# A change to a kernel

A Trainium2 kernel in raw Bass. Each change is traced through the code before it is run; then its result is given, and at the end why.

## The inputs

From the reference program:

~~~python
kernel_name = 'mk_xattn_ffn_d2_seqx_r4_8068d3'
~~~

The reference program's inputs, by name, type and shape:

~~~text
x: float32 [4, 512, 256]
ctx_1024: float32 [4, 512, 256]
mask_Bx1xSxS2_ik1: int32 [4, 1, 512, 512]
L0_xattn_wq: float32 [256, 256]
L0_xattn_bq: float32 [256]
L0_xattn_wk: float32 [256, 256]
L0_xattn_bk: float32 [256]
L0_xattn_wv: float32 [256, 256]
L0_xattn_bv: float32 [256]
L0_xattn_wo: float32 [256, 256]
L0_xattn_bo: float32 [256]
L0_xattn_pos_bias: float32 [512, 512]
L0_xattn_gamma: float32 [256]
L0_xattn_beta: float32 [256]
L0_xattn_w1: float32 [256, 1024]
L0_xattn_b1: float32 [1024]
L0_xattn_w2: float32 [1024, 256]
L0_xattn_b2: float32 [256]
L0_ffn_router_w: float32 [256, 64]
L0_ffn_router_b: float32 [64]
L0_ffn_w1: float32 [64, 256, 64]
L0_ffn_b1: float32 [64, 64]
L0_ffn_w2: float32 [64, 64, 256]
L0_ffn_b2: float32 [64, 256]
L0_ffn_sw1: float32 [2, 256, 512]
L0_ffn_sb1: float32 [2, 512]
L0_ffn_sw2: float32 [2, 512, 256]
L0_ffn_sb2: float32 [2, 256]
L1_xattn_Wq: float32 [256, 256]
L1_xattn_bq: float32 [256]
L1_xattn_Wk: float32 [256, 256]
L1_xattn_bk: float32 [256]
L1_xattn_Wv: float32 [256, 256]
L1_xattn_bv: float32 [256]
L1_xattn_Wo: float32 [256, 256]
L1_xattn_bo: float32 [256]
L1_ffn_w1: float32 [1024, 256]
L1_ffn_b1: float32 [1024]
L1_ffn_w2: float32 [256, 1024]
L1_ffn_b2: float32 [256]
~~~

## The kernel

This version passes the check below. Parts that the changes do not touch are left out, as marked.

~~~python
from contextlib import ExitStack, contextmanager
import concourse.bass as bass
from concourse import mybir
F32 = mybir.dt.float32
FR = mybir.dt.float32r
BF16 = mybir.dt.bfloat16
I32 = mybir.dt.int32
ALU = mybir.AluOpType
ACT = mybir.ActivationFunctionType
AX = mybir.AxisListType
ds = bass.ds
P = 128
B, T, D, H = 4, 512, 256, 1024
C = D // P
NT = B * T // P
TT = T // P
HT = H // P
E, K_TOP, HE = 64, 8, 64
GR = E * HE // H
EG = E // GR
HEADS, HD = 16, 16
HPB = 4
BAND = 64
EPS = 1e-5
NEG = -(2.0 ** 100)
PASSES = ((0, 0), (1, 0), (0, 1))
class Shared:
    pass
class Chain:
    def __init__(self, eng, sem, start, per, passed=None):
        self.eng, self.sem, self.start, self.per, self.passed, self.k = eng, sem, start, per, passed, 0
    def inc(self, ins):
        self.k += 1
        ins.then_inc(self.sem, 1)
    def wait(self):
        self.eng.wait_ge(self.sem, self.start + self.k)
    def hold(self):
        self.wait()
        self.eng.sem_inc(self.passed, 1)
    def link(self, ins):
        self.inc(ins)
        self.wait()
    def end(self):
        assert self.k == self.per, (self.k, self.per)
def f(ap):
    return ap.bitcast(F32)
class Norm:
    def __init__(self, sb, sem, name):
        self.st6 = sb(name + "_st6", [P, TT, 6], F32)
        self.mv = sb(name + "_mv", [P, TT, 2], F32)
        self.var = sb(name + "_var", [P, TT], F32)
        self.rstd = sb(name + "_rstd", [P, TT], F32)
        self.stats = sem(name + "_stats")
        self.var_eps = sem(name + "_var_eps")
        self.root = sem(name + "_root")
        self.passed = sem("pool_passed")
def norm_stats(dve, nm, chain, src):
    for tt in range(TT):
        chain.inc(dve.bn_stats(nm.st6[:, tt, :], src(tt)))
    chain.hold()
    for tt in range(TT):
        dve.bn_aggr(nm.mv[:, tt, :], nm.st6[:, tt, :]).then_inc(nm.stats, 1)
def norm_apply(dve, nm, n, chain, src, dst):
    dve.wait_ge(nm.root, n + 1)
    for tt in range(TT):
        chain.inc(dve.tensor_scalar(dst(tt), src(tt), nm.mv[:, tt, 0:1], nm.rstd[:, tt:tt + 1],
                                    ALU.subtract, ALU.mult))
def norm_scaled(dve, nm, n, chain, src, mid, gamma, shift, dst):
    dve.wait_ge(nm.root, n + 1)
    for tt in range(TT):
        chain.inc(dve.scalar_tensor_tensor(out=mid(tt), in0=src(tt), scalar=nm.mv[:, tt, 0:1], in1=gamma,
                                           op0=ALU.subtract, op1=ALU.mult))
    chain.wait()
    for tt in range(TT):
        chain.inc(dve.scalar_tensor_tensor(out=dst(tt), in0=mid(tt), scalar=nm.rstd[:, tt:tt + 1], in1=shift(tt),
                                           op0=ALU.mult, op1=ALU.add))
def norm_pool(pool, nm, n, power):
    pool.wait_ge(nm.stats, n * TT + TT)
    pool.sem_inc(nm.passed, 1)
    pool.tensor_scalar(nm.var[:, :], nm.mv[:, :, 1], EPS, 0.0, ALU.add, ALU.add).then_inc(nm.var_eps, 1)
    pool.wait_ge(nm.var_eps, n + 1)
    pool.tensor_tensor(nm.rstd[:, :], nm.var[:, :], power[:, 0:TT], ALU.pow).then_inc(nm.root, 1)
class Turn:
    def __init__(self, sem, name, banks):
        self.banks = banks
        self.ready = sem(name + "_turn_in")
        self.turned = sem(name + "_turned")
        self.hi = sem(name + "_turn_hi")
        self.lo = sem(name + "_turn_lo")
def turn_pe(pe, tn, n, src, ident):
    pe.wait_ge(tn.ready, n + 1)
    for c in range(C):
        pe.wait_ge(tn.lo, n * C + c + 1)
        for tt in range(TT):
            last = pe.transpose(tn.banks[c][:, tt * P:(tt + 1) * P], src(tt)[:, c * P:(c + 1) * P], ident)
        last.then_inc(tn.turned, 1)
def turn_act(act, tn, n, hi):
    for c in range(C):
        act.wait_ge(tn.turned, n * C + c + 1)
        act.activation(hi(c), tn.banks[c][:, :], ACT.Copy).then_inc(tn.hi, 1)
def turn_dve(dve, tn, n, hi, lo):
    for c in range(C):
        dve.wait_ge(tn.hi, n * C + c + 1)
        dve.tensor_tensor(lo(c), tn.banks[c][:, :], f(hi(c)), ALU.subtract).then_inc(tn.lo, 1)
def products(pe, out, lhs, rhs, chunks=C, passes=PASSES, start=True, stop=True, skip=False):
    n, m = 0, chunks * len(passes)
    for c in range(chunks):
        for a, b in passes:
            last = pe.matmul(out, lhs(a, c), rhs(b, c), start=start and n == 0, stop=stop and n == m - 1,
                             skip_group_check=skip)
            n += 1
    return last
RING = 4
LAG = 2
class Mlp:
    def __init__(self, sb, ps, sem, name, groups, gated=0):
        self.groups, self.gated = groups, gated
        self.hid = [ps(f"{name}_hid{i}", [P, T], F32) for i in range(2)]
        self.y = [ps(f"{name}_y{i}", [P, 2 * D], F32) for i in range(2)]
        self.hs = sb(name + "_hs", [P, 2, T], F32)
        self.h = [sb(f"{name}_h{'hl'[i]}", [P, RING, T], FR) for i in range(2)]
# ... lines 122 to 139 left out
def mlp_stream(eng, m, step, batch_end=None):
    for s in range(LAG):
        step(Tile(0, 0, s, s == 0), Tile(0, 0, s - 1) if s else None, None)
    def batch(q, i, peeled):
# ... lines 144 to 155 left out
def mlp_pe(pe, m, weights, xt, new_group=None, p1=PASSES, p2=PASSES):
    pe.sem_inc(m.h_used, RING)
    def step(cur, _, back):
        if cur is not None:
# ... lines 160 to 163 left out
            w1 = weights(cur.q)[0]
            products(pe, m.hid[cur.t % 2][:, :], lambda a, c: w1(a, c, cur.t), x, passes=p1).then_inc(m.hid_ready, 1)
        if back is not None:
            t, w2 = back.t, weights(back.q)[1]
# ... lines 168 to 170 left out
            for tt in range(TT):
                last = products(pe, m.y[tt // 2][:, (tt % 2) * D:(tt % 2 + 1) * D],
# ... lines 173 to 176 left out
def mlp_act(act, m, func, bias, scale=None):
    act.sem_inc(m.activated, 2)
    def step(cur, prev, _):
        if cur is not None:
# ... lines 181 to 185 left out
            act.activation(m.hs[:, cur.t % 2, :], m.hid[cur.t % 2][:, :], func, bias=bias(cur),
                           scale=1.0 if scale is None else scale(cur)).then_inc(m.activated, 1)
# ... lines 188 to 192 left out
def mlp_dve(dve, m, add_y):
# ... lines 194 to 197 left out
    def low(prev):
        r = prev.t % RING
        src = m.ms[:, r, :] if prev.q < m.gated else m.hs[:, prev.t % 2, :]
        if prev.q < m.gated:
            dve.wait_ge(m.hi_gated, prev.n + 1)
        else:
            dve.wait_ge(m.hi_plain, prev.n + 1 - m.gated * B * HT)
        dve.tensor_tensor(m.h[1][:, r, :], src, f(m.h[0][:, r, :]), ALU.subtract).then_inc(m.split, 1)
# ... lines 206 to 221 left out
    def batch_end(q, i):
        dve.wait_ge(m.h_used, Tile(q, i, HT).n + RING)
        for j in range(2):
            last = add_y(q, i, j, m.y[j][:, :].rearrange("p (t d) -> p t d", d=D))
# ... lines 226 to 232 left out
    return sum(COLS[n] for n in names[:names.index(name)]) + j
def tile_of(buf, i):
    return lambda tt: buf[:, ds(i * TT + tt, 1), :].rearrange("p a d -> p (a d)")
def own(buf):
    return lambda tt: buf[:, tt, :]
def split_dma(sp, s, dst, srcs):
    for j, src in enumerate(srcs):
        sp.dma_start(dst[:, j], src.rearrange("(c p) n -> p c n", p=P)).then_inc(s, 16)
def build(nc, a, out):
    with ExitStack() as whole:
        def maker(stack):
            def sb(name, shape, dt):
                return stack.enter_context(nc.sbuf_tensor(name, shape, dt))
            def ps(name, shape, dt):
                return stack.enter_context(nc.psum_tensor(name, shape, dt))
            return sb, ps
        sems = {}
        def sem(name):
            if name not in sems:
                sems[name] = nc.alloc_semaphore(name=name)
            return sems[name]
        @contextmanager
        def own_semaphores():
            kept, before = dict(sems), nc.snapshot_sems()
            yield
            nc.clear_and_free_semaphores(nc.allocated_since(before))
            nc.all_engine_barrier()
            sems.clear()
            sems.update(kept)
        g = Shared()
        g.a, g.out, g.sem = a, out, sem
        sb, _ = maker(whole)
        g.x_res = sb("x_res", [P, NT, D], F32)
        g.ident = sb("ident", [P, P], F32)
        g.power = sb("power", [P, TT], F32)
# ... lines 268 to 272 left out
        g.w_split = sem("w_split")
        g.col = lambda name, j=0: g.cols[:, col_at(name, j):col_at(name, j) + 1]
        g.row = lambda name: g.rows[:, ROWS.index(name), :]
        g.xT_of = lambda i: (lambda q, c: g.xT[q][:, c, ds(i * T, T)])
        g.W1, g.W2 = [], []
        def group_buffers(stack, k):
            gsb, _ = maker(stack)
            g.W1.append([gsb(f"W1_{k}{p}", [P, C, H], FR) for p in "hl"])
            g.W2.append([gsb(f"W2_{k}{p}", [P, HT, D], FR) for p in "hl"])
        with ExitStack() as st:
            g.xT = [maker(st)[0](f"xT_{p}", [P, C, B * T], FR) for p in "hl"]
            group_buffers(st, 0)
            g.attn = maker(st)[0]("attn", [P, NT, D], F32)
            sem("pool_passed"), sem("dve_passed")
            with ExitStack() as st1, own_semaphores():
                aft_phase(nc, g, *maker(st1))
# ... lines 289 to 298 stand in the diff
            attention_phase(nc, g, *maker(st1))
        with ExitStack() as st1:
            sb1, ps1 = maker(st1)
            g.xT = [sb1(f"xF_{p}", [P, C, B * T], FR) for p in "hl"]
            g.S1 = sb1("S1", [P, C, H], FR)
            g.S2 = sb1("S2", [P, HT, D], FR)
            g.alpha1 = sb1("alpha1", [P, HT], F32)
            g.alpha2 = sb1("alpha2", [P, D], F32)
            with ExitStack() as st2:
                binary_phase(nc, g, *maker(st2))
            ffn1_phase(nc, g, sb1, ps1)
def group_dma(sp, g, k):
    if k:
        sp.wait_ge(g.w_split, 4 * k)
    name1, name2, at = (("w1_0", "w2_0", 0) if k == 0 else ("ew1", "ew2", (k - 1) * H) if k <= GR
                        else ("sw1", "sw2", 0) if k == GR + 1 else ("w1_1", "w2_1", 0))
    sp.dma_start(g.w_stage[:, 0, :].rearrange("p (c n) -> p c n", c=C),
                 g.a[name1][:, at:at + H].rearrange("(c p) n -> p c n", p=P)).then_inc(g.w_staged, 16)
    sp.dma_start(g.w_stage[:, 1, :].rearrange("p (t n) -> p t n", t=HT),
                 g.a[name2][at:at + H, :].rearrange("(t p) n -> p t n", p=P)).then_inc(g.w_staged, 16)
def group_split(pool, g, k):
    pool.wait_ge(g.w_staged, 32 * (k + 1))
    for j, w in enumerate((g.W1, g.W2)):
        hi, lo = (w[k % 2][q][:, :, :].rearrange("p a b -> p (a b)") for q in range(2))
        pool.tensor_copy(hi, g.w_stage[:, j, :]).then_inc(g.w_split, 1)
        pool.wait_ge(g.w_split, 4 * k + 2 * j + 1)
        pool.tensor_tensor(lo, g.w_stage[:, j, :], f(hi), ALU.subtract).then_inc(g.w_split, 1)
def group_weights(g, k):
    return (lambda q, c, t: g.W1[k % 2][q][:, c, t * P:(t + 1) * P]), (lambda q, t: g.W2[k % 2][q][:, t, :])
def aft_phase(nc, g, sb, ps):
    a, sem = g.a, g.sem
# ... lines 330 to 332 left out
    W = [sb(f"aft_w{p}", [P, 4, C, D], FR) for p in "hl"]
    pos = sb("aft_pos", [P, TT, T], F32)
    npm = sb("aft_npm", [P, TT], F32)
    ewT = [sb(f"aft_ewT{p}", [P, TT, T], FR) for p in "hl"]
    emb = sb("aft_emb", [P, TT, D], F32)
    embT = [sb(f"aft_embT{p}", [P, C, T], FR) for p in "hl"]
# ... lines 339 to 341 left out
    ekT = [sb(f"aft_ekT{p}", [P, TT, D], FR) for p in "hl"]
    ekvT = [sb(f"aft_ekvT{p}", [P, TT, D], FR) for p in "hl"]
    y, yT = ekv, embT
    z = pos[:, :, :].rearrange("p a b -> p (a b)")[:, 0:TT * D].rearrange("p (t d) -> p t d", d=D)
    TP = [ps(f"aft_tp{i}", [P, T], F32) for i in range(2)]
    KB = [ps(f"aft_k{i}", [P, T], F32) for i in range(2)]
    VB = [ps(f"aft_v{i}", [P, T], F32) for i in range(2)]
    QB = [ps(f"aft_q{i}", [P, T], F32) for i in range(2)]
    nm, tn = Norm(sb, sem, "aft"), Turn(sem, "aft", TP)
    s_x, s_w, s_pos, s_ctx = (sem("aft_" + n) for n in ("x_loaded", "w_loaded", "pos_loaded", "ctx_loaded"))
    s_wh, s_wl, s_rest = sem("aft_w_hi"), sem("aft_w_lo"), sem("aft_other_batches_loaded")
    s_band, s_npm, s_ew = sem("aft_band"), sem("aft_npm_done"), sem("aft_ew_done")
    s_ewt, s_ewh, s_ewl = sem("aft_ew_turned"), sem("aft_ew_hi"), sem("aft_ew_lo")
    s_c, s_pass = sem("aft_dve_chain"), sem("dve_passed")
# ... lines 356 to 359 left out
    PRE, PER, LAST = 16, 32, 17
    def n_emb(i):
        return 2 * i - 1
    def n_attn(i, last=False):
        return 2 * i + (1 if last else 2)
    with nc.Block() as block:
        @block.sync
        def _(sp):
# ... lines 368 to 379 left out
        def _(act):
# ... lines 381 to 392 left out
            def exponentials(i):
# ... lines 394 to 418 left out
        def _(pool):
# ... lines 420 to 434 left out
        def _(dve):
# ... lines 436 to 464 left out
            def main(i, ch, following):
                for src, dst, hi, lo in ((KB, ekT, s["ekTh"], s["ekTl"]), (VB, ekvT, s["ekvTh"], s["ekvTl"])):
                    for j in range(2):
                        dve.wait_ge(hi, 2 * i + j + 1)
                        dve.tensor_tensor(dst[1][:, 2 * j:2 * j + 2, :], src[j][:, :].rearrange("p (t d) -> p t d", d=D),
                                          f(dst[0][:, 2 * j:2 * j + 2, :]), ALU.subtract).then_inc(lo, 1)
# ... lines 471 to 473 left out
                for c in range(C):
# ... lines 475 to 477 left out
                    ch.inc(dve.reciprocal(sg[:, c, :], sg[:, c, :]))
                ch.wait()
                for c in range(C):
                    dve.wait_ge(s["num"], 2 * i + c + 1)
                    dve.tensor_tensor(y[:, c, :], KB[c][:, :], sg[:, c, :], ALU.mult).then_inc(s["y"], 1)
                if following:
                    emb_norm(i + 1, n_emb(i + 1), ch)
                for c in range(C):
                    dve.wait_ge(s["yh"], 2 * i + c + 1)
                    dve.tensor_tensor(yT[1][:, c, :], y[:, c, :], f(yT[0][:, c, :]), ALU.subtract).then_inc(s["yl"], 1)
            def attention(i, ch):
                dve.wait_ge(s["attn"], i + 1)
                for j in range(2):
                    dve.tensor_tensor(z[:, 2 * j:2 * j + 2, :], QB[j][:, :].rearrange("p (t d) -> p t d", d=D),
                                      g.attn[:, ds(i * TT + 2 * j, 2), :], ALU.add).then_inc(s["z"], 1)
            def attention_norm(i, n, ch):
                dve.wait_ge(s["z"], 2 * i + 2)
                dve.sem_inc(s_pass, 1)
                norm_stats(dve, nm, ch, own(z))
# ... lines 497 to 503 stand in the diff
            ch = Chain(dve, s_c, 0, PRE, s_pass)
            emb_stats(0, ch)
            emb_norm(0, 0, ch)
            dve.wait_ge(s_ctx, 16)
            dve.wait_ge(g.consts, 48)
            emb_add(0, 0, ch)
            ch.inc(dve.tensor_scalar(nbq[:, :], g.cols[:, col_at("bq0"):col_at("bq0") + C], -1.0, None, ALU.mult))
            dve.wait_ge(s_band, 2)
            dve.tensor_reduce(npm[:, :], pos[:, :, :], AX.X, ALU.max, negate=True).then_inc(s_npm, 1)
            dve.wait_ge(s_wh, 1)
            dve.tensor_tensor(W[1][:, :, :, :], wst, f(W[0][:, :, :, :]), ALU.subtract).then_inc(s_wl, 1)
            turn_emb(0)
            for jc in range(TT):
                dve.wait_ge(s_ewh, jc + 1)
                dve.tensor_tensor(ewT[1][:, jc, :], QB[jc % 2][:, :], f(ewT[0][:, jc, :]), ALU.subtract)\
                   .then_inc(s_ewl, 1)
            k_max(0, ch)
            ch.end()
# ... lines 522 to 541 left out
        def _(pe):
# ... lines 543 to 545 left out
            for jc in range(TT):
                if jc >= 2:
                    pe.wait_ge(s_ewl, jc - 1)
                for tt in range(TT):
                    last = pe.transpose(QB[jc % 2][:, tt * P:(tt + 1) * P], pos[:, tt, jc * P:(jc + 1) * P],
# ... lines 551 to 561 left out
            def turn_weights(i, src, banks, inn, done):
                pe.wait_ge(inn, 2 * i + 2)
                for jc in range(TT):
                    for c in range(C):
                        at = (jc % 2) * D + c * P
                        last = pe.transpose(banks[jc // 2][:, at:at + P], src[:, c, jc * P:(jc + 1) * P], g.ident[:, :])
                    if jc % 2:
                        last.then_inc(done, 1)
# ... lines 570 to 573 left out
            def main(i):
                for src, banks, inn, done in ((ekT, TP, s["ekTl"], s["den"]), (ekvT, KB, s["ekvTl"], s["num"])):
                    pe.wait_ge(inn, 2 * i + 2)
                    for c in range(C):
                        products(pe, banks[c][:, :], lambda q, jc: src[q][:, jc, c * P:(c + 1) * P],
                                 lambda q, jc: ewT[q][:, jc, :], chunks=TT).then_inc(done, 1)
                pe.wait_ge(s["yl"], 2 * i + 2)
                for tt in range(TT):
                    last = products(pe, QB[tt // 2][:, (tt % 2) * D:(tt % 2 + 1) * D],
                                    lambda q, c: yT[q][:, c, tt * P:(tt + 1) * P], lambda q, c: W[q][:, 3, c, :],
                                    start=tt % 2 == 0, skip=True)
                last.then_inc(s["attn"], 1)
            project(0, 0, lambda: pe.wait_ge(s_ewl, TT))
            turn_ek(0)
            turn_ekv(0)
            with pe.Fori(0, B - 1) as i:
                main(i)
                turn_pe(pe, tn, n_emb(i + 1), own(emb), g.ident[:, :])
                project(i + 1, n_emb(i + 1), lambda: pe.wait_ge(s["z"], 2 * i + 2))
                turn_ek(i + 1)
                turn_pe(pe, tn, n_attn(i), own(z), g.ident[:, :])
                turn_ekv(i + 1)
            main(B - 1)
# ... lines 597 to 790 stand in the diff
    with nc.Block() as block:
        @block.sync
        def _(sp):
            def gates(q, i):
                for t in range(HT):
                    sp.wait_ge(m.gate_used, q * B * HT + i * HT + t + 1)
                    e = q * EG + 2 * t
                    for x in range(2):
                        sp.dma_start(m.gate[HE * x:HE * x + HE, t % RING, :],
                                     g.cw[e + x, ds(i * T, T)].partition_broadcast(HE)).then_inc(m.gate_loaded[t % RING], 16)
            for q in range(GR):
                gates(q, 0)
                if q + 3 < GR + 2:
                    group_dma(sp, g, q + 3)
                with sp.Fori(1, B) as i:
                    gates(q, i)
        @block.gpsimd
        def _(pool):
            for k in range(2, GR + 2):
                if k > 2:
                    pool.wait_ge(m.h_used, RING + (k - 2) * B * HT)
                group_split(pool, g, k)
        @block.tensor
        def _(pe):
            def new_group(q):
                pe.wait_ge(g.w_split, 4 * (q + 2))
            mlp_pe(pe, m, lambda q: group_weights(g, q + 1), g.xT_of, new_group=new_group)
        @block.scalar
        def _(act):
            mlp_act(act, m, ACT.Silu,
                    lambda tile: g.col("eb1", tile.q * HT + tile.t) if tile.q < GR else g.col("sb1", tile.t))
        @block.vector
        def _(dve):
            def add_y(q, i, j, y):
                dst = g.x_res[:, ds(i * TT + 2 * j, 2), :]
                return dve.tensor_tensor(dst, y, dst, ALU.add)
            mlp_dve(dve, m, add_y)
class NormTurn:
    def __init__(self, g, sb, name, xn, banks):
        self.g, self.xn = g, xn
        self.nm, self.tn = Norm(sb, g.sem, name), Turn(g.sem, name, banks)
        self.s_c, self.s_pass = g.sem(name + "_norm_chain"), g.sem("dve_passed")
# ... lines 833 to 835 left out
    def act(self, act, mid, before=B - 1):
        for first, last in ((0, before), (before, B)):
# ... lines 838 to 841 left out
    def dve(self, dve, mid):
        g, nm, tn = self.g, self.nm, self.tn
# ... lines 844 to 847 left out
        def turn(i):
            turn_dve(dve, tn, i, lambda c: g.xT_of(i)(0, c), lambda c: g.xT_of(i)(1, c))
        dve.sem_inc(tn.lo, C)
        ch = Chain(dve, self.s_c, 0, 2 * TT, self.s_pass)
# ... lines 852 to 883 left out
def attention_phase(nc, g, sb, ps):
    a, sem = g.a, g.sem
    WP = [sb(f"at_w{p}", [P, 3, C, D], FR) for p in "hl"]
    WO = [sb(f"at_wo{p}", [P, 6, D], FR) for p in "hl"]
    cT = [sb(f"at_cT{p}", [P, C, T], FR) for p in "hl"]
    xTa = [sb(f"at_xT{p}", [P, C, T], FR) for p in "hl"]
    kS = [sb(f"at_k{p}", [P, T], FR) for p in "hl"]
    qS = [sb(f"at_q{p}", [P, T], FR) for p in "hl"]
# ... lines 892 to 895 left out
    PH = [sb(f"at_p{p}", [P, 2, 2 * T], FR) for p in "hl"]
# ... lines 897 to 900 left out
    ON = [sb(f"at_on{p}", [P, 3, T], FR) for p in "hl"]
# ... lines 902 to 905 left out
    kq = nc.dram_tensor("at_heads", (2, 4, P, T), F32).ap()
# ... lines 907 to 909 left out
    xn = stage[:, 6 * T:8 * T].rearrange("p (t d) -> p t d", t=TT)
# ... lines 911 to 913 left out
    PT = [ps(f"at_pt{i}", [P, 2, T], F32) for i in range(2)]
    OB = ps("at_o", [P, T], F32)
    MB = ps("at_m", [P, T], F32)
    nm = Norm(sb, sem, "at")
    s_pass = sem("dve_passed")
    s_c, s_w, s_wh, s_wl, s_zero = (sem("at_" + n) for n in ("chain", "w_loaded", "w_hi", "w_lo", "zeroed"))
# ... lines 920 to 928 left out
    uses = {use: n for n, use in enumerate(order)}
    released = {"turn": "tl", "k": "kl", "q": "ql", "v": "vs", "y": "yu"}
    FILL = 12 * 16
    def x_of(b):
        return lambda tt: g.x_res[:, b * TT + tt, :]
    def pr_of(t):
        return PR[:, t % 4, :, :]
    with nc.Block() as block:
        @block.sync
        def _(sp):
# ... lines 939 to 954 left out
            def fill_half(u, half):
# ... lines 956 to 959 left out
                for x in range(2):
                    for k, (kl, ql) in enumerate(STACK):
                        dst = slice(64 * x + 16 * k, 64 * x + 16 * k + 16)
                        for part, tile in ((kl, KP[dst, 2 * half:2 * half + 2, :]),
                                           (2 + ql, QP[dst, 4 * half + x:4 * half + x + 3:2, :])):
                            src = kq[u % 2, part, :, :].rearrange("(c x r) t -> x r c t", x=2, r=HD)
# ... lines 966 to 1068 left out
            def add_bias(b):
                pool.wait_ge(s["xn"], TT * b + TT)
                x_b = g.x_res[:, b * TT:(b + 1) * TT, :]
                pool.tensor_tensor(x_b, x_b, tiles(g.row("bo1"), TT), ALU.add).then_inc(s["bo"], 1)
# ... lines 1073 to 1123 left out
            def turn(n):
                act.wait_ge(s["tp"], n + 1)
                if n >= 2:
                    act.wait_ge(s["qb"], n - n % 2)
                act.activation(xTa[0][:, n % 2, :], MB[:, :], ACT.Copy).then_inc(s["th"], 1)
# ... lines 1129 to 1303 left out
            def turn(n):
                b, c = divmod(n, 2)
                bk = spare("turn", n)
                pe.wait_ge(s["xn"], TT * b + TT)
                for tt in range(TT):
                    last = pe.transpose(bk[:, tt * P:(tt + 1) * P], xn[:, tt, c * P:(c + 1) * P], g.ident[:, :])
                last.then_inc(s["tp"], 1)
# ... lines 1311 to 1406 left out
    a, sem = g.a, g.sem
    xn = sb("bi_xn", [P, TT, D], F32)
    mag = sb("bi_mag", [P, 2, 2 * H], F32)
    low = sb("bi_low", [P, 2, 2 * H], F32)
    ones = sb("bi_ones", [P, P], F32)
    TP = [ps(f"bi_tp{i}", [P, T], F32) for i in range(2)]
# ... lines 1413 to 1419 left out
        def _(sp):
            sp.dma_start(g.w_stage[:, 0, :].rearrange("p (c n) -> p c n", c=C),
                         a["w1_1"].rearrange("(c p) n -> p c n", p=P)).then_inc(s_l, 16)
            sp.dma_start(g.w_stage[:, 1, :].rearrange("p (t n) -> p t n", t=HT),
                         a["w2_1"].rearrange("(t p) n -> p t n", p=P)).then_inc(s_l, 16)
        @block.gpsimd
        def _(pool):
            nt.pool(pool)
        @block.scalar
        def _(act):
            def magnitudes():
                act.wait_ge(s_l, 32)
                for j in range(2):
                    act.activation(mag[:, j, :], g.w_stage[:, j, :], ACT.Abs).then_inc(s_m, 1)
            nt.act(act, magnitudes, 2)
# ... lines 1435 to 1464 left out
def ffn1_phase(nc, g, sb, ps):
    m = Mlp(sb, ps, g.sem, "ffn1", 1)
    fin = sb("f1_fin", [P, 2, 2, D], F32)
    s_c, s_out = g.sem("f1_dve_chain"), g.sem("out_stored")
    o = g.out.rearrange("(t p) d -> p t d", p=P)
    PER = 5
    with nc.Block() as block:
        @block.sync
        def _(sp):
            with sp.Fori(0, B) as i:
                sp.wait_ge(m.y_used, i + 2)
                sp.dma_start(o[:, ds(i * TT, TT), :], g.x_res[:, ds(i * TT, TT), :]).then_inc(s_out, 16)
            sp.wait_ge(s_out, 16 * B)
        @block.tensor
        def _(pe):
            weights = (lambda q, c, t: g.S1[:, c, t * P:(t + 1) * P]), (lambda q, t: g.S2[:, t, :])
            mlp_pe(pe, m, lambda q: weights, g.xT_of, p1=((0, 0), (0, 1)), p2=((0, 0), (1, 0)))
        @block.scalar
        def _(act):
            mlp_act(act, m, ACT.Gelu, lambda tile: g.col("b1_1", tile.t),
                    scale=lambda tile: g.alpha1[:, tile.t:tile.t + 1])
        @block.vector
        def _(dve):
            chains = {}
            def add_y(q, i, j, y):
# ... lines 1490 to 1495 left out
                ins = dve.tensor_tensor(dst, dst, fin[:, j], ALU.add)
# ... lines 1497 to 1504 left out
    row = np.arange(P)
# ... lines 1506 to 1527 left out
    rb, eb2 = v["L0_ffn_router_b"], v["L0_ffn_b2"]
    col = {"bq0": v["L0_xattn_bq"], "bk0": v["L0_xattn_bk"], "bv0": v["L0_xattn_bv"], "b1_0": v["L0_xattn_b1"],
           "rb": np.concatenate([rb, rb]), "eb1": v["L0_ffn_b1"], "sb1": v["L0_ffn_sb1"], "bq1": v["L1_xattn_bq"],
           "bk1": v["L1_xattn_bk"], "b1_1": v["L1_ffn_b1"]}
    row = {"bo0": v["L0_xattn_bo"], "gamma": v["L0_xattn_gamma"], "beta": v["L0_xattn_beta"], "b2_0": v["L0_xattn_b2"],
           "sb2a": v["L0_ffn_sb2"][0], "sb2b": v["L0_ffn_sb2"][1], "bv1": v["L1_xattn_bv"], "bo1": v["L1_xattn_bo"],
           "b2_1": v["L1_ffn_b2"]}
    rw = v["L0_ffn_router_w"]
# ... lines 1536 to 1562 left out
~~~

## The check

Each version is built for the chip and then run in the instruction-level simulator with its race detector on. The run must end, and the outputs must be finite and agree with the reference within bounds. A version can fail by a data race, a semaphore race, a deadlock, NaN or inf, wrong values, a read of memory that it has not written, or a refusal by the build. The simulator fills memory that was never written with NaN and refuses most reads of bytes that still belong to an earlier tile.

## Change 1, to the kernel above

~~~diff
--- before.py
+++ after.py
@@ -289,10 +289,8 @@
             with ExitStack() as st1:
                 group_buffers(st1, 1)
                 g.cw = nc.dram_tensor("expert_weights", (E, B * T), F32).ap()
-                with ExitStack() as st2:
-                    ffn0_phase(nc, g, *maker(st2))
-                with ExitStack() as st2:
-                    router_phase(nc, g, *maker(st2))
+                with ExitStack() as st2, own_semaphores():
+                    front_phase(nc, g, *maker(st2))
                 with ExitStack() as st2:
                     moe_phase(nc, g, *maker(st2))
         with ExitStack() as st1:
@@ -497,7 +495,7 @@
                 norm_scaled(dve, nm, n, ch, own(z), own(z), g.row("gamma"), lambda tt: g.row("beta"), own(z))
                 ch.wait()
                 dve.sem_inc(tn.ready, 1)
-                ch.inc(dve.tensor_copy(g.attn[:, ds(i * TT, TT), :], z))
+                ch.inc(dve.tensor_tensor(g.attn[:, ds(i * TT, TT), :], z, tiles(g.row("b2_0"), TT), ALU.add))
             def turn_attention(i, n):
                 turn_dve(dve, tn, n, lambda c: g.xT_of(i)(0, c), lambda c: g.xT_of(i)(1, c))
             dve.wait_ge(s_x, 16)
@@ -597,194 +595,312 @@
             turn_pe(pe, tn, n_attn(B - 1, True), own(z), g.ident[:, :])
 def tiles(row, n=2):
     return row.unsqueeze(1).to_broadcast([P, n, D])
-def ffn0_phase(nc, g, sb, ps):
-    m = Mlp(sb, ps, g.sem, "ffn0", 1)
-    s_b2, s_beta = g.sem("ffn0_b2_added"), g.sem("ffn0_beta_added")
-    with nc.Block() as block:
-        @block.sync
-        def _(sp):
-            group_dma(sp, g, 2)
-        @block.gpsimd
-        def _(pool):
-            pool.tensor_tensor(g.attn[:, :, :], g.attn[:, :, :], tiles(g.row("b2_0"), NT), ALU.add).then_inc(s_b2, 1)
-            pool.tensor_tensor(g.x_res[:, :, :], g.x_res[:, :, :], tiles(g.row("beta"), NT), ALU.add).then_inc(s_beta, 1)
-            group_split(pool, g, 1)
-            pool.wait_ge(s_beta, 1)
-        @block.tensor
-        def _(pe):
-            pe.wait_ge(g.w_split, 4)
-            mlp_pe(pe, m, lambda q: group_weights(g, 0), g.xT_of)
-        @block.scalar
-        def _(act):
-            mlp_act(act, m, ACT.Relu, lambda tile: g.col("b1_0", tile.t))
-        @block.vector
-        def _(dve):
-            def add_y(q, i, j, y):
-                dst = g.attn[:, ds(i * TT + 2 * j, 2), :]
-                dve.wait_ge(s_b2, 1)
-                return dve.tensor_tensor(dst, y, dst, ALU.add)
-            mlp_dve(dve, m, add_y)
-def router_phase(nc, g, sb, ps):
+def front_phase(nc, g, sb, ps):
     a, sem = g.a, g.sem
+    SLOTS, LAST = HT, B * HT
+    hs = sb("f0_hs", [P, 2, T], F32)
+    h = [sb(f"f0_h{p}", [P, RING, T], FR) for p in "hl"]
+    xh = sb("rt_xh", [P, TT, D], F32)
     xn = sb("rt_xn", [P, TT, D], F32)
     rws = sb("rt_rws", [P, C, P], F32)
     RW = [sb(f"rt_rw{p}", [P, C, P], FR) for p in "hl"]
     b2s = sb("rt_b2s", [P, D], F32)
     B2 = [sb(f"rt_b2{p}", [P, D], FR) for p in "hl"]
+    sb2 = sb("rt_sb2", [P, D], F32)
+    st6 = sb("rt_st6", [P, 2, TT, 6], F32)
+    mv = sb("rt_mv", [P, 2, TT, 2], F32)
+    var = sb("rt_var", [P, 2, TT], F32)
+    rstd = sb("rt_rstd", [P, 2, TT], F32)
+    neg = sb("rt_neg", [P, 2, TT], F32)
+    shift = sb("rt_shift", [P, 2, TT], F32)
     lgT = sb("rt_lgT", [P, T], F32)
     lg = sb("rt_lg", [P, TT, E], F32)
     left = sb("rt_left", [P, TT, E], F32)
     top = sb("rt_top", [P, TT, K_TOP], F32)
     ntop = sb("rt_ntop", [P, TT], F32)
     ex = sb("rt_ex", [P, TT, E], F32)
-    tot = sb("rt_tot", [P, TT], F32)
+    tot = sb("rt_tot", [P, 2, TT], F32)
     cwx = sb("rt_cwx", [P, TT, GR, 2, EG], FR)
     cwTs = sb("rt_cwTs", [P, T], FR)
-    cwo = sb("rt_cwo", [P, B, 2, P], F32)
-    TP = [ps(f"rt_tp{i}", [P, T], F32) for i in range(2)]
-    LG, LT, CT, EB = (ps("rt_" + n, [P, T], F32) for n in ("lgp", "ltp", "ctp", "ebp"))
-    YB = [ps(f"rt_yb{i}", [P, 2 * D], F32) for i in range(2)]
-    nm, tn = Norm(sb, sem, "rt"), Turn(sem, "rt", TP)
-    s_w, s_wh, s_wl, s_c = (sem("rt_" + n) for n in ("w_loaded", "w_hi", "w_lo", "dve_chain"))
-    s_pass = sem("dve_passed")
-    s = {n: sem("rt_s_" + n) for n in ("lg", "lgT", "lt", "ntop", "ex", "cwx", "ct", "cwTs", "yb", "et", "cwo")}
-    s_cw = sem("rt_cw_stored")
-    sb2 = sb("rt_sb2", [P, D], F32)
-    s_sum, s_sb2 = sem("rt_sb2_summed"), sem("rt_sb2_added")
-    PRE, PER, LAST = 20, 40, 20
+    cwo = sb("rt_cwo", [P, 2, 2, P], F32)
+    HB = [ps(f"f0_hid{i}", [P, T], F32) for i in range(2)]
+    YF = [ps(f"f0_y{i}", [P, 2 * D], F32) for i in range(2)]
+    R = [ps(f"rt_r{i}", [P, T], F32) for i in range(4)]
+    names = ("w", "wh", "wl", "sum", "beta", "hid", "act", "hi", "lo", "y", "yadd", "bn1", "mv1", "eps1", "root1", "sh1",
+             "xh", "xg", "new", "bn2", "mv2", "eps2", "root2", "sh2", "xn", "sb2", "tx", "txh", "txl", "lg", "lgT", "lt",
+             "lgs", "top", "ntop", "gone", "kept", "ex", "exk", "tot", "inv", "cw", "cwh", "cwl", "ct", "cwo", "cwTs", "yb",
+             "out", "cws")
+    s = {n: sem("fr_" + n) for n in names}
+    def x_of(b):
+        return g.x_res[:, b * TT:(b + 1) * TT, :]
+    def attn_of(b):
+        return g.attn[:, b * TT:(b + 1) * TT, :]
+    def xT_of(b, q, c):
+        return g.xT[q][:, c, b * T:(b + 1) * T]
+    w1, w2 = group_weights(g, 0)
     with nc.Block() as block:
         @block.sync
         def _(sp):
-            sp.dma_start(rws[:, :, :], a["rw"].rearrange("(c p) n -> p c n", p=P)).then_inc(s_w, 16)
-            sp.dma_start(b2s[:, :], a["eb2"]).then_inc(s_w, 16)
-            with sp.Fori(0, B) as i:
-                sp.wait_ge(s["cwo"], i + 1)
+            sp.dma_start(rws[:, :, :], a["rw"].rearrange("(c p) n -> p c n", p=P)).then_inc(s["w"], 16)
+            sp.dma_start(b2s[:, :], a["eb2"]).then_inc(s["w"], 16)
+            group_dma(sp, g, 2)
+            for b in range(B):
+                sp.wait_ge(s["cwo"], b + 1)
                 for x in range(2):
-                    sp.dma_start(g.cw[:, ds(i * T, T)].rearrange("e (j x p) -> e j x p", j=2, x=2)[:, :, x, :],
-                                 cwo[E * x:E * x + E, ds(i, 1), :, :].rearrange("e o j p -> e (o j) p"))\
-                        .then_inc(s_cw, 16)
-            sp.wait_ge(s_cw, 32 * B)
+                    sp.dma_start(g.cw[:, b * T:(b + 1) * T].rearrange("e (j x p) -> e j x p", j=2, x=2)[:, :, x, :],
+                                 cwo[E * x:E * x + E, b % 2, :, :]).then_inc(s["cws"], 16)
+            sp.wait_ge(s["cws"], 32 * B)
         @block.gpsimd
         def _(pool):
-            pool.tensor_tensor(sb2[:, :], g.row("sb2a"), g.row("sb2b"), ALU.add).then_inc(s_sum, 1)
-            def roots(i):
-                norm_pool(pool, nm, 2 * i, g.power)
-                norm_pool(pool, nm, 2 * i + 1, g.power)
-            def add_sb2(i):
-                pool.wait_ge(tn.ready, i + 1)
-                pool.sem_inc(nm.passed, 1)
-                x_b = g.x_res[:, ds(i * TT, TT), :]
-                pool.tensor_tensor(x_b, x_b, tiles(sb2[:, :], TT), ALU.add).then_inc(s_sb2, 1)
-            roots(0)
-            pool.wait_ge(s_sum, 1)
-            with pool.Fori(0, B - 1) as i:
-                add_sb2(i)
-                roots(i + 1)
-            add_sb2(B - 1)
+            def root(b, k, bn, eps, rt, sh):
+                pool.wait_ge(bn, TT * b + TT)
+                pool.tensor_scalar(var[:, k, :], mv[:, k, :, 1], EPS, 0.0, ALU.add, ALU.add).then_inc(eps, 1)
+                pool.tensor_scalar(neg[:, k, :], mv[:, k, :, 0], -1.0, 0.0, ALU.mult, ALU.add).then_inc(eps, 1)
+                pool.wait_ge(eps, 2 * b + 2)
+                pool.tensor_tensor(rstd[:, k, :], var[:, k, :], g.power[:, 0:TT], ALU.pow).then_inc(rt, 1)
+                pool.wait_ge(rt, b + 1)
+                pool.tensor_tensor(shift[:, k, :], neg[:, k, :], rstd[:, k, :], ALU.mult).then_inc(sh, 1)
+            def add_beta(b):
+                for j in range(2):
+                    part = g.x_res[:, b * TT + 2 * j:b * TT + 2 * j + 2, :]
+                    pool.tensor_tensor(part, part, tiles(g.row("beta")), ALU.add).then_inc(s["beta"], 1)
+            def add_sb2(b):
+                pool.wait_ge(s["xn"], TT * b + TT)
+                for j in range(2):
+                    part = g.x_res[:, b * TT + 2 * j:b * TT + 2 * j + 2, :]
+                    pool.tensor_tensor(part, part, tiles(sb2[:, :]), ALU.add).then_inc(s["sb2"], 1)
+            pool.tensor_tensor(sb2[:, :], g.row("sb2a"), g.row("sb2b"), ALU.add).then_inc(s["sum"], 1)
+            for b in range(B):
+                add_beta(b)
+            group_split(pool, g, 1)
+            pool.wait_ge(s["sum"], 1)
+            for b in range(B):
+                root(b, 0, s["mv1"], s["eps1"], s["root1"], s["sh1"])
+                root(b, 1, s["mv2"], s["eps2"], s["root2"], s["sh2"])
+                add_sb2(b)
         @block.scalar
         def _(act):
-            act.wait_ge(s_w, 32)
-            act.activation(RW[0][:, :, :], rws[:, :, :], ACT.Copy).then_inc(s_wh, 1)
-            act.activation(B2[0][:, :], b2s[:, :], ACT.Copy).then_inc(s_wh, 1)
-            with act.Fori(0, B) as i:
-                turn_act(act, tn, i, lambda c: g.xT_of(i)(0, c))
-                act.wait_ge(s["lg"], i + 1)
-                act.activation(lgT[:, :], LG[:, :], ACT.Identity, bias=g.col("rb")).then_inc(s["lgT"], 1)
-                act.wait_ge(s["ntop"], i + 1)
+            def relu(n):
+                act.wait_ge(s["hid"], n + 1)
+                if n >= 2:
+                    act.wait_ge(s["lo"], n - 1)
+                act.activation(hs[:, n % 2, :], HB[n % 2][:, :], ACT.Relu, bias=g.col("b1_0", n % HT)).then_inc(s["act"], 1)
+            def high(n):
+                act.wait_ge(s["act"], n + 1)
+                if n >= RING:
+                    act.wait_ge(s["y"], n - RING + 1)
+                act.activation(h[0][:, n % RING, :], hs[:, n % 2, :], ACT.Copy).then_inc(s["hi"], 1)
+            def centre(b, k, src, dst, ready, was, uses, done):
+                act.wait_ge(ready, b + 1)
+                if b:
+                    act.wait_ge(was, uses * b)
+                for tt in range(TT):
+                    act.activation(dst[:, tt, :], src[:, tt, :], ACT.Identity, bias=shift[:, k, tt:tt + 1],
+                                   scale=rstd[:, k, tt:tt + 1]).then_inc(done, 1)
+            def turn_high(b):
+                for c in range(C):
+                    act.wait_ge(s["tx"], C * b + c + 1)
+                    act.activation(xT_of(b, 0, c), R[c][:, :], ACT.Copy).then_inc(s["txh"], 1)
+            def logits(b):
+                act.wait_ge(s["lg"], b + 1)
+                if b:
+                    act.wait_ge(s["lt"], b)
+                act.activation(lgT[:, :], R[2][:, :], ACT.Identity, bias=g.col("rb")).then_inc(s["lgT"], 1)
+            def exponentials(b):
+                act.wait_ge(s["ntop"], b + 1)
+                if b:
+                    act.wait_ge(s["ct"], b)
                 for tt in range(TT):
                     act.activation(ex[:, tt, :], lg[:, tt, :], ACT.Exp, bias=ntop[:, tt:tt + 1]).then_inc(s["ex"], 1)
-                act.wait_ge(s["et"], i + 1)
-                act.activation(cwo[:, ds(i, 1), :, :].rearrange("p o j n -> p (o j n)"), EB[:, 0:2 * P], ACT.Copy)\
-                   .then_inc(s["cwo"], 1)
-                act.wait_ge(s["ct"], i + 1)
-                act.activation(cwTs[:, :], CT[:, :], ACT.Copy).then_inc(s["cwTs"], 1)
+            def weights(b):
+                act.wait_ge(s["ct"], b + 1)
+                if b >= 2:
+                    act.wait_ge(s["cws"], 32 * (b - 1))
+                act.activation(cwo[:, b % 2, :, :].rearrange("p j n -> p (j n)"), R[1][:, 0:2 * P], ACT.Copy)\
+                    .then_inc(s["cwo"], 1)
+                if b:
+                    act.wait_ge(s["yb"], b)
+                act.activation(cwTs[:, :], R[0][:, :], ACT.Copy).then_inc(s["cwTs"], 1)
+            act.wait_ge(s["w"], 32)
+            act.activation(RW[0][:, :, :], rws[:, :, :], ACT.Copy).then_inc(s["wh"], 1)
+            act.activation(B2[0][:, :], b2s[:, :], ACT.Copy).then_inc(s["wh"], 1)
+            for i in range(B + 2):
+                for t in range(SLOTS):
+                    n = i * SLOTS + t
+                    if n < LAST:
+                        relu(n)
+                    if 1 <= n <= LAST:
+                        high(n - 1)
+                    if t == 0 and i >= 2:
+                        turn_high(i - 2)
+                    if t == 2 and i >= 2:
+                        logits(i - 2)
+                    if t == 3 and 1 <= i <= B:
+                        centre(i - 1, 0, attn_of(i - 1), xh, s["sh1"], s["new"], 1, s["xh"])
+                    if t == 4 and i >= 2:
+                        exponentials(i - 2)
+                    if t == 6:
+                        if 1 <= i <= B:
+                            centre(i - 1, 1, x_of(i - 1), xn, s["sh2"], s["tx"], C, s["xn"])
+                        if i >= 2:
+                            weights(i - 2)
         @block.vector
         def _(dve):
-            dve.sem_inc(tn.lo, C)
-            def x_new(i, ch):
-                norm_scaled(dve, nm, 2 * i, ch, tile_of(g.attn, i), own(xn), g.row("gamma"), tile_of(g.x_res, i),
-                            tile_of(g.x_res, i))
-            def x_stats(i, ch):
-                ch.hold()
-                norm_stats(dve, nm, ch, tile_of(g.x_res, i))
-            def x_norm(i, ch):
-                norm_apply(dve, nm, 2 * i + 1, ch, tile_of(g.x_res, i), own(xn))
-                ch.wait()
-                dve.sem_inc(tn.ready, 1)
-            ch = Chain(dve, s_c, 0, PRE, s_pass)
-            norm_stats(dve, nm, ch, tile_of(g.attn, 0))
-            x_new(0, ch)
-            x_stats(0, ch)
-            x_norm(0, ch)
-            ch.end()
-            dve.wait_ge(s_wh, 2)
-            dve.tensor_tensor(RW[1][:, :, :], rws[:, :, :], f(RW[0][:, :, :]), ALU.subtract).then_inc(s_wl, 1)
-            dve.tensor_tensor(B2[1][:, :], b2s[:, :], f(B2[0][:, :]), ALU.subtract).then_inc(s_wl, 1)
-            def batch(i, ch, following):
-                turn_dve(dve, tn, i, lambda c: g.xT_of(i)(0, c), lambda c: g.xT_of(i)(1, c))
-                if following:
-                    norm_stats(dve, nm, ch, tile_of(g.attn, i + 1))
-                    x_new(i + 1, ch)
-                dve.wait_ge(s["lt"], i + 1)
-                ch.inc(dve.tensor_copy(lg[:, :, :], LT[:, :].rearrange("p (t e) -> p t e", t=TT)[:, :, 0:E]))
-                ch.hold()
+            def low(n):
+                dve.wait_ge(s["hi"], n + 1)
+                dve.tensor_tensor(h[1][:, n % RING, :], hs[:, n % 2, :], f(h[0][:, n % RING, :]), ALU.subtract)\
+                    .then_inc(s["lo"], 1)
+            def add_y(b):
+                dve.wait_ge(s["y"], HT * b + HT)
+                for j in range(2):
+                    dst = g.attn[:, b * TT + 2 * j:b * TT + 2 * j + 2, :]
+                    dve.tensor_tensor(dst, YF[j][:, :].rearrange("p (t d) -> p t d", d=D), dst, ALU.add).then_inc(s["yadd"], 1)
+            def stats(b, k, src, ready, count, bn, done):
+                dve.wait_ge(ready, count)
                 for tt in range(TT):
-                    ch.inc(dve.max(top[:, tt, :], lg[:, tt, :]))
-                ch.wait()
+                    dve.bn_stats(st6[:, k, tt, :], src[:, tt, :]).then_inc(bn, 1)
+                dve.wait_ge(bn, TT * b + TT)
+                for tt in range(TT):
+                    dve.bn_aggr(mv[:, k, tt, :], st6[:, k, tt, :]).then_inc(done, 1)
+            def new_x(b):
+                dve.wait_ge(s["xh"], TT * b + TT)
+                dve.tensor_tensor(xh[:, :, :], xh[:, :, :], tiles(g.row("gamma"), TT), ALU.mult).then_inc(s["xg"], 1)
+                dve.wait_ge(s["xg"], b + 1)
+                dve.wait_ge(s["beta"], 2 * B)
+                dve.tensor_tensor(x_of(b), x_of(b), xh[:, :, :], ALU.add).then_inc(s["new"], 1)
+            def turn_low(b):
+                for c in range(C):
+                    dve.wait_ge(s["txh"], C * b + c + 1)
+                    dve.tensor_tensor(xT_of(b, 1, c), R[c][:, :], f(xT_of(b, 0, c)), ALU.subtract).then_inc(s["txl"], 1)
+            def choose(b):
+                dve.wait_ge(s["lt"], b + 1)
+                dve.tensor_copy(lg[:, :, :], R[3][:, :].rearrange("p (t e) -> p t e", t=TT)[:, :, 0:E]).then_inc(s["lgs"], 1)
+                dve.wait_ge(s["lgs"], b + 1)
+                for tt in range(TT):
+                    dve.max(top[:, tt, :], lg[:, tt, :]).then_inc(s["top"], 1)
+                dve.wait_ge(s["top"], TT * b + TT)
                 dve.tensor_scalar(ntop[:, :], top[:, :, 0], -1.0, None, ALU.mult).then_inc(s["ntop"], 1)
                 for tt in range(TT):
-                    ch.inc(dve.match_replace(left[:, tt, :], top[:, tt, :], lg[:, tt, :], -3e38))
-                ch.wait()
-                ch.link(dve.tensor_tensor(left[:, :, :], lg[:, :, :], left[:, :, :], ALU.not_equal))
-                dve.wait_ge(s["ex"], TT * i + TT)
-                ch.link(dve.tensor_tensor(ex[:, :, :], ex[:, :, :], left[:, :, :], ALU.mult))
-                ch.link(dve.tensor_reduce(tot[:, :], ex[:, :, :], AX.X, ALU.add))
-                ch.link(dve.reciprocal(tot[:, :], tot[:, :]))
-                for tt in range(TT):
-                    ch.inc(dve.tensor_scalar(ex[:, tt, :], ex[:, tt, :], tot[:, tt:tt + 1], None, ALU.mult))
-                ch.wait()
+                    dve.match_replace(left[:, tt, :], top[:, tt, :], lg[:, tt, :], -3e38).then_inc(s["gone"], 1)
+                dve.wait_ge(s["gone"], TT * b + TT)
+                dve.tensor_tensor(left[:, :, :], lg[:, :, :], left[:, :, :], ALU.not_equal).then_inc(s["kept"], 1)
+            def normalise(b):
+                dve.wait_ge(s["ex"], TT * b + TT)
+                dve.wait_ge(s["kept"], b + 1)
+                dve.tensor_tensor(ex[:, :, :], ex[:, :, :], left[:, :, :], ALU.mult).then_inc(s["exk"], 1)
+                dve.wait_ge(s["exk"], b + 1)
+                dve.tensor_reduce(tot[:, 0, :], ex[:, :, :], AX.X, ALU.add).then_inc(s["tot"], 1)
+                dve.wait_ge(s["tot"], b + 1)
+                dve.reciprocal(tot[:, 1, :], tot[:, 0, :]).then_inc(s["inv"], 1)
+                dve.wait_ge(s["inv"], b + 1)
+                dve.tensor_tensor(ex[:, :, :], ex[:, :, :], tot[:, 1, :].unsqueeze(2).to_broadcast([P, TT, E]), ALU.mult)\
+                    .then_inc(s["cw"], 1)
+                dve.wait_ge(s["cw"], b + 1)
                 cw = ex[:, :, :].rearrange("p t (g e) -> p t g e", g=GR)
-                ch.link(dve.tensor_copy(cwx[:, :, :, 0, :], cw))
-                dve.tensor_tensor(cwx[:, :, :, 1, :], cw, f(cwx[:, :, :, 0, :]), ALU.subtract).then_inc(s["cwx"], 1)
-                if following:
-                    x_stats(i + 1, ch)
-                    x_norm(i + 1, ch)
-                dve.wait_ge(s_sb2, i + 1)
-                dve.wait_ge(s["yb"], i + 1)
+                dve.tensor_copy(cwx[:, :, :, 0, :], cw).then_inc(s["cwh"], 1)
+                dve.wait_ge(s["cwh"], b + 1)
+                dve.tensor_tensor(cwx[:, :, :, 1, :], cw, f(cwx[:, :, :, 0, :]), ALU.subtract).then_inc(s["cwl"], 1)
+            def add_bias(b):
+                dve.wait_ge(s["sb2"], 2 * b + 2)
+                dve.wait_ge(s["yb"], b + 1)
                 for j in range(2):
-                    dst = g.x_res[:, ds(i * TT + 2 * j, 2), :]
-                    ch.inc(dve.tensor_tensor(dst, YB[j][:, :].rearrange("p (t d) -> p t d", d=D), dst, ALU.add))
-                ch.wait()
-                ch.end()
-            with dve.Fori(0, B - 1) as i:
-                batch(i, Chain(dve, s_c, PRE + i * PER, PER, s_pass), True)
-            batch(B - 1, Chain(dve, s_c, PRE + (B - 1) * PER, LAST, s_pass), False)
+                    dst = g.x_res[:, b * TT + 2 * j:b * TT + 2 * j + 2, :]
+                    dve.tensor_tensor(dst, R[2 + j][:, :].rearrange("p (t d) -> p t d", d=D), dst, ALU.add).then_inc(s["out"], 1)
+            dve.wait_ge(s["wh"], 2)
+            dve.tensor_tensor(RW[1][:, :, :], rws[:, :, :], f(RW[0][:, :, :]), ALU.subtract).then_inc(s["wl"], 1)
+            dve.tensor_tensor(B2[1][:, :], b2s[:, :], f(B2[0][:, :]), ALU.subtract).then_inc(s["wl"], 1)
+            for i in range(B + 2):
+                for t in range(SLOTS):
+                    n = i * SLOTS + t
+                    if t == 2 and 1 <= i <= B:
+                        add_y(i - 1)
+                    if 1 <= n <= LAST:
+                        low(n - 1)
+                    if t == 0 and i >= 3:
+                        add_bias(i - 3)
+                    if t == 1 and i >= 2:
+                        turn_low(i - 2)
+                    if t == 2 and 1 <= i <= B:
+                        stats(i - 1, 0, attn_of(i - 1), s["yadd"], 2 * (i - 1) + 2, s["bn1"], s["mv1"])
+                    if t == 3 and i >= 2:
+                        choose(i - 2)
+                    if t == 4 and 1 <= i <= B:
+                        new_x(i - 1)
+                        stats(i - 1, 1, x_of(i - 1), s["new"], i, s["bn2"], s["mv2"])
+                    if t == 5 and i >= 2:
+                        normalise(i - 2)
+            add_bias(B - 1)
         @block.tensor
         def _(pe):
-            pe.wait_ge(s_wl, 2)
-            with pe.Fori(0, B) as i:
-                turn_pe(pe, tn, i, own(xn), g.ident[:, :])
-                pe.wait_ge(tn.lo, C * i + 2 * C)
-                products(pe, LG[:, :], lambda q, c: RW[q][:, c, :], g.xT_of(i)).then_inc(s["lg"], 1)
-                pe.wait_ge(s["lgT"], i + 1)
+            def hidden(n):
+                b, t = divmod(n, HT)
+                if n >= 2:
+                    pe.wait_ge(s["act"], n - 1)
+                products(pe, HB[n % 2][:, :], lambda q, c: w1(q, c, t), lambda q, c: xT_of(b, q, c)).then_inc(s["hid"], 1)
+            def output(n):
+                b, t = divmod(n, HT)
+                pe.wait_ge(s["lo"], n + 1)
+                if t == 0 and b:
+                    pe.wait_ge(s["yadd"], 2 * b)
                 for tt in range(TT):
-                    last = pe.transpose(LT[:, tt * P:(tt + 1) * P], lgT[:, tt * P:(tt + 1) * P], g.ident[:, :])
+                    last = products(pe, YF[tt // 2][:, (tt % 2) * D:(tt % 2 + 1) * D],
+                                    lambda q, c: h[q][:, n % RING, tt * P:(tt + 1) * P], lambda q, c: w2(q, t), chunks=1,
+                                    start=t == 0 and tt % 2 == 0, stop=t == HT - 1, skip=True)
+                last.then_inc(s["y"], 1)
+            def turn(b):
+                pe.wait_ge(s["xn"], TT * b + TT)
+                if b:
+                    pe.wait_ge(s["cwTs"], b)
+                for c in range(C):
+                    for tt in range(TT):
+                        last = pe.transpose(R[c][:, tt * P:(tt + 1) * P], xn[:, tt, c * P:(c + 1) * P], g.ident[:, :])
+                    last.then_inc(s["tx"], 1)
+            def logits(b):
+                pe.wait_ge(s["wl"], 2)
+                pe.wait_ge(s["txl"], C * b + C)
+                if b:
+                    pe.wait_ge(s["out"], 2 * b)
+                products(pe, R[2][:, :], lambda q, c: RW[q][:, c, :], lambda q, c: xT_of(b, q, c)).then_inc(s["lg"], 1)
+            def turn_logits(b):
+                pe.wait_ge(s["lgT"], b + 1)
+                for tt in range(TT):
+                    last = pe.transpose(R[3][:, tt * P:(tt + 1) * P], lgT[:, tt * P:(tt + 1) * P], g.ident[:, :])
                 last.then_inc(s["lt"], 1)
-                pe.wait_ge(s["cwx"], i + 1)
+            def turn_weights(b):
+                pe.wait_ge(s["cwl"], b + 1)
                 for j in range(2):
-                    last = pe.transpose(EB[:, j * P:(j + 1) * P],
-                                        ex[:, 2 * j:2 * j + 2, :].rearrange("p t e -> p (t e)"), g.ident[:, :])
-                last.then_inc(s["et"], 1)
+                    pe.transpose(R[1][:, j * P:(j + 1) * P],
+                                 ex[:, 2 * j:2 * j + 2, :].rearrange("p t e -> p (t e)"), g.ident[:, :])
                 for tt in range(TT):
-                    last = pe.transpose(CT[:, tt * P:(tt + 1) * P],
+                    last = pe.transpose(R[0][:, tt * P:(tt + 1) * P],
                                         f(cwx[:, tt, :, :, :].rearrange("p g q e -> p (g q e)")), g.ident[:, :])
                 last.then_inc(s["ct"], 1)
-                pe.wait_ge(s["cwTs"], i + 1)
+            def biases(b):
+                pe.wait_ge(s["cwTs"], b + 1)
                 for tt in range(TT):
                     for q in range(2):
-                        last = pe.matmul(YB[tt // 2][:, (tt % 2) * D:(tt % 2 + 1) * D], cwTs[:, tt * P:(tt + 1) * P],
+                        last = pe.matmul(R[2 + tt // 2][:, (tt % 2) * D:(tt % 2 + 1) * D], cwTs[:, tt * P:(tt + 1) * P],
                                          B2[q][:, :], start=tt % 2 == 0 and q == 0, stop=q == 1, skip_group_check=True)
                 last.then_inc(s["yb"], 1)
+            pe.wait_ge(g.w_split, 4)
+            for i in range(B + 2):
+                for t in range(SLOTS):
+                    n = i * SLOTS + t
+                    if n < LAST:
+                        hidden(n)
+                    if i >= 2:
+                        if t == 2:
+                            logits(i - 2)
+                        if t == 3:
+                            turn_logits(i - 2)
+                        if t == 6:
+                            turn_weights(i - 2)
+                        if t == 7:
+                            biases(i - 2)
+                    if 2 <= n < LAST + 2:
+                        output(n - 2)
+                    if t == 7 and 1 <= i <= B:
+                        turn(i - 1)
 def moe_phase(nc, g, sb, ps):
     a, sem = g.a, g.sem
     m = Mlp(sb, ps, sem, "moe", GR + 1, gated=GR)
~~~

### Trace

1. Hunks in order.
 - Hunk 1: `ffn0_phase` and `router_phase` become `front_phase` under `own_semaphores()`.
 - Hunk 2: the copy into `g.attn` becomes an add of row `b2_0`.
 - Hunk 3: one unrolled phase. PSUM is `HB` x2, `YF` x2, `R` x4. SBUF gains `hs`, `h`, `xh`, `xn`, double `st6/mv/var/rstd/neg/shift`, and `cwo` cut from B slots to two. About 50 semaphores are named `fr_*`; `cws` counts the stores of `cwo`.

2. Hunk 2. The new add still goes through one `ch.inc`, so the chain count is unchanged. `z` is [P,4,256] and `tiles(...,TT)` is [P,4,256]. `g.attn` now holds z+b2 for all batches, which the removed Pool add did before; its wait `s_b2` went with it. The rows are constants, and `dve.wait_ge(g.consts, 48)` precedes. This closes.

3. Hunk 1. Are outer semaphores cleared? Only those allocated since the snapshot are, and `g.w_split` and `g.w_staged` are older. `group_dma(sp, g, 2)` waits for `w_split` 8, which `group_split(pool, g, 1)` brings; its own increments go to `w_staged`, which survives. Pool reaches that split right after `add_beta`, with nothing upstream of it waiting on SP. PSUM takes 2+2+4 = 8 banks, the whole of it. The new SBUF tiles come to about 47 KiB, largely the old two phases together. The full total cannot be formed with certainty because lines 268 to 272 are left out.

4. MLP ring. `relu(n)` overwrites `hs[n%2]` after `lo >= n-1`, so low(n-2) is finished. `high(n)` overwrites `h[0][n%4]` after `y >= n-3`, so output(n-4) is finished. `hidden(n)` reuses `HB[n%2]` after `act >= n-1`. For n=8, `output(8)` waits `yadd >= 2`. `add_y(0)` stands at DVE i=1,t=2 and needs y=8, which output(7) gives at PE step 9, before output(8) at step 10. In `YF`, only t=0 with even tt starts, and the odd half overwrites cleared bits, as the Trainium skill's PSUM page describes for groups on disjoint columns. Sound.

5. Norms. For b=0, `stats` raises `mv1` to 4, Pool waits 4, `eps` reaches 2, then `rt` 1, `sh1` 1; ACT centres. For b=1, can Pool overwrite `rstd[:,0]` while ACT still reads it? DVE ran `new_x(0)` after `xh >= 4` before stats(1), so no. For k=1, `add_sb2(0)` held Pool for `xn >= 4`. `xh` reuse waits `new >= b`, and `xn` reuse waits `tx >= 2b`. The identity is (attn-mean)*rstd through bias `shift`, then gamma, then x+beta, which is the old arithmetic. `new_x` waits `beta >= 8`, and all eight come from the one Pool queue.

6. `R` banks. turn(b) writes R[0] and R[1] after `cwTs >= b`, the last ACT read. turn_weights writes them after `cwl`, downstream of `txl`. logits(b) writes R[2] after `out >= 2b`. biases(b) writes R[2] and R[3] after `cwTs`, downstream of `lgT` and `lgs`. Each is ordered.

7. Could the queues lock? Taking a middle trip, i=2:
 - ACT t=0 turn_high(0) needs `tx`, from PE i=1,t=7, which needs `xn` from ACT i=1,t=6.
 - DVE t=1 gives `txl`; PE t=2 logits; ACT t=2 `lgT`; PE t=3; DVE t=3 choose; ACT t=4 exponentials; DVE t=5 normalise; PE t=6; ACT t=6 weights; PE t=7 biases.
 - DVE t=4 new_x needs `xh` from ACT t=3, which needs stats at DVE t=2.

 Every need points to an earlier slot. On the last trip, i=5, batch 3 runs, and `add_bias(B-1)` follows the loop. No cycle.

8. Small router buffers. `ex(b)` waits `ct >= b`, after the transposes read ex and cwx. `lgT` waits `lt >= b`. `cwTs` waits `yb >= b`. `lg` and `ntop` are rewritten after normalise(b-1) waited for `ex`. These hold.

9. `cwo`, now two slots. ACT: `if b >= 2: act.wait_ge(s["cws"], 32 * (b - 1))`, then a write of `cwo[:, b % 2]`. SP: `sp.wait_ge(s["cwo"], b + 1)`, then two stores, each `.then_inc(s["cws"], 16)`. At b=2 ACT waits for 32, meaning that batch 0's two stores have read slot 0. Can batch 1's stores already be counting?
 - ACT weights(0) raises `cwo` to 1; SP issues stores A0 and A1.
 - ACT weights(1) has no `cws` wait (b < 2) and raises `cwo` to 2.
 - SP then issues A2 and A3. No SP wait on `cws` stands between; its only one is `32 * B` at the end.

 So four DMAs may be in flight on one semaphore, and 32 can be reached with A0 plus A2, or with partial counts of all four, while A1 still reads slot 0.

10. Does queue order rescue it? The Trainium skill's DMA page says that completion is not FIFO per issuing engine, and that two DMAs in flight on one semaphore can let a threshold pass before the earlier one has landed. The gap of a whole batch between weights(0) and weights(1) is time, not an order. Does anything between them wait for `cws`? PE, DVE and Pool never name it. So the wait at b=2 can be met by different increments, and the same holds at b=3 with 64. The old code had a slot per batch and waited only for the full total, so its count was unambiguous.

11. Weighing. The shared `cws` count is a fault of ordering visible at b=2 on every schedule: the wait does not identify the stores it stands for. Its consequence would be an overwrite of slot 0 under a store, a data race, but the ambiguous wait comes first. Values would most likely still be right in the simulator, and no deadlock, space or operand fault was found. The forecast is that the race detector will report a semaphore race on `fr_cws`.

Verdict before the run: it fails with a semaphore race (chance of passing: 17 in 100).

### Result

The version failed with a semaphore race.

~~~text
SemaphoreRace: Activation (I-1389) waits for semaphore $154 fr_cws >= 32, which can be met by SP (I-1007) (incremented it to 16), SP (I-1008) (incremented it to 32) and also by SP (I-1010) (incremented it to 48), SP (I-1011) (incremented it to 64): on hardware the wait may pass after either.
~~~

## Trying a fix

Steps 9 and 10 found this fault. Activation I-1389 is `weights(2)` waiting for `fr_cws >= 32`; SP I-1007 and I-1008 are batch 0's stores, and I-1010 and I-1011 are batch 1's. The repair tried here gives each `cwo` slot its own count.

~~~diff
--- before.py
+++ after.py
@@ -630,5 +630,5 @@
              "xh", "xg", "new", "bn2", "mv2", "eps2", "root2", "sh2", "xn", "sb2", "tx", "txh", "txl", "lg", "lgT", "lt",
              "lgs", "top", "ntop", "gone", "kept", "ex", "exk", "tot", "inv", "cw", "cwh", "cwl", "ct", "cwo", "cwTs", "yb",
-             "out", "cws")
+             "out", "cws0", "cws1")
     s = {n: sem("fr_" + n) for n in names}
     def x_of(b):
@@ -649,6 +649,7 @@
                 for x in range(2):
                     sp.dma_start(g.cw[:, b * T:(b + 1) * T].rearrange("e (j x p) -> e j x p", j=2, x=2)[:, :, x, :],
-                                 cwo[E * x:E * x + E, b % 2, :, :]).then_inc(s["cws"], 16)
-            sp.wait_ge(s["cws"], 32 * B)
+                                 cwo[E * x:E * x + E, b % 2, :, :]).then_inc(s[f"cws{b % 2}"], 16)
+            for x in range(2):
+                sp.wait_ge(s[f"cws{x}"], 32 * (B // 2))
         @block.gpsimd
         def _(pool):
@@ -716,5 +717,5 @@
                 act.wait_ge(s["ct"], b + 1)
                 if b >= 2:
-                    act.wait_ge(s["cws"], 32 * (b - 1))
+                    act.wait_ge(s[f"cws{b % 2}"], 32 * (b // 2))
                 act.activation(cwo[:, b % 2, :, :].rearrange("p j n -> p (j n)"), R[1][:, 0:2 * P], ACT.Copy)\
                     .then_inc(s["cwo"], 1)
~~~

Batch 2 waits for 32 on `cws0`, batch 3 for 32 on `cws1`. The next stores on each count follow that wait through `cwo`, so only the intended two can meet it. SP ends at 64 on both, covering all eight stores. One more semaphore is needed, and no SBUF or PSUM. The other waits appear ordered; the left-out lines and a fault hidden behind this first stop are the remaining risk. Chance of passing: 86 in 100.

The patched version passed the check.

The pass bears out the shared count as the fault and one count per slot as the cure. The patched version was not run on a chip. No added order is in excess: the first two batches' stores may still be in flight together, and both `cwo` slots stay. The price is one more semaphore. The printed code shows no other place to mend. The first two hunks were not tested alone.

## Why change 1 failed

The deciding rule, from the Trainium skill's DMA page and the message: a DMA's packets may be spread over several DMA engines, nothing is ordered across engines, and DMAs in flight together on one semaphore all add to its count, so a partial count does not say which of them is done.

Before the change `cwo` had B slots and only the full total was awaited. A chip would be exposed too: ACT could overwrite slot 0 under an unfinished store. The page measured such an early pass on trn2; this kernel was not run there.

The trace in hindsight. The forecast was right. Step 9 decided it, and step 10 confirmed that no other engine waits on the count.

Step 7 has false words: "Every need points to an earlier slot". Its own list has ACT's `logits` at t=2 needing PE's `logits` at t=2, and `choose` at t=3 needing `turn_logits` at t=3. Needs point to an earlier or the same slot; the listed chain still forms no cycle.

One of step 9's two ways to reach 32 is doubtful on a chip. Each store has 64 partitions on one side and 64 rows on the other, so by the page's rule all four stores use the same 16 engines. On each engine A2's increment lands after A1's, so A2 cannot be complete while A1 is not. Partial counts of all four stores are enough for the early pass, so the finding stands.

Step 3 left the SBUF total open because lines are left out. The patched version allocates the same tiles and passed, which settles that doubt. Step 1 lists `hs`, `h` and `xn` among the tiles that SBUF gains, though `Mlp` already allocated the first two for `ffn0_phase` and `router_phase` already had `rt_xn`; nothing rests on it.

To carry over. When a buffer written out by DMA is cut from one slot per batch to a few reused slots, check whether a later slot's stores can add to the count that guards reuse; if they can, give each slot its own semaphore, or order the later stores after the wait or after the increments that it counts.
